# Full DLRM forward kernel: per-table count matrices multiplied by split fp16 embedding tables, both MLPs and the pairwise dot-product stage, with hand-placed semaphores on five engines

A Trainium2 kernel in raw Bass, reviewed for correctness before it was run.

## The reference

~~~python
import numpy as np
import jax
import jax.numpy as jnp
def _softmax(x, axis=-1):
    return jax.nn.softmax(x, axis=axis)
def _gelu(x):
    return jax.nn.gelu(x, approximate=True)
def _silu(x):
    return jax.nn.silu(x)
def _sigmoid(x):
    return jax.nn.sigmoid(x)
def _layernorm(x, axis=-1, eps=1e-05):
    m = jnp.mean(x, axis=axis, keepdims=True)
    v = jnp.var(x, axis=axis, keepdims=True)
    return (x - m) / jnp.sqrt(v + eps)
def _scatter_add(tgt, idx, src, axis=0):
    return tgt.at[idx].add(src)
def _segment_sum(src, seg, n):
    return jax.ops.segment_sum(src, seg, n)
kernel_name = 'mk_rec_standalone_d1_rec_r8_9b014a'
def setup_inputs(seed: int=0):
    np.random.seed(seed)
    _w = jnp.asarray
    def _rec_inputs():
        import jax
        import jax.numpy as jnp
        _rk = jax.random.key(seed)
        r_dense_x = -0.00142785 + 1.00275 * jax.random.normal(jax.random.fold_in(_rk, 1), (2048, 13), jnp.float32)
        r_indices = jax.random.randint(jax.random.fold_in(_rk, 2), (26, 2048, 20), 0, 12500, jnp.int32)
        return (r_dense_x, r_indices)
    r_dense_x, r_indices = _rec_inputs()
    def _L0_rec_setup():
        import jax, jax.numpy as jnp
        import numpy as np
        T_TABLES, N_ROWS, M_SPA = (26, 12500, 64)
        BATCH, L_POOL = (512, 20)
        LN_BOT = [13, 512, 256, 64]
        LN_TOP = [415, 512, 256, 1]
        def _mlp_params(key, ln):
            ws, bs = ([], [])
            for i, (n, m) in enumerate(zip(ln[:-1], ln[1:])):
                kw, kb = jax.random.split(jax.random.fold_in(key, i))
                ws.append((jax.random.normal(kw, (m, n), dtype=jnp.float32) * np.sqrt(2.0 / (m + n))).astype(jnp.float32))
                bs.append((jax.random.normal(kb, (m,), dtype=jnp.float32) * np.sqrt(1.0 / m)).astype(jnp.float32))
            return (ws, bs)
        def _mlp(x, params, sigmoid_last):
            n = len(params)
            for i, (w, b) in enumerate(params):
                x = x @ w.T + b
                x = jax.nn.sigmoid(x) if sigmoid_last and i == n - 1 else jax.nn.relu(x)
            return x
        def _forward(dense_x, tables, indices, bot, top):
            x = _mlp(dense_x, bot, sigmoid_last=False)
            pooled = jax.vmap(lambda tab, ix: jnp.take(tab, ix, axis=0).sum(axis=1))(tables, indices)
            Tcat = jnp.concatenate([x[:, None, :], jnp.transpose(pooled, (1, 0, 2))], axis=1)
            Z = jnp.einsum('bim,bjm->bij', Tcat, Tcat)
            ni = T_TABLES + 1
            li, lj = jnp.tril_indices(ni, k=-1)
            R = jnp.concatenate([x, Z[:, li, lj]], axis=1)
            return _mlp(R, top, sigmoid_last=True)
        key = jax.random.key(seed)
        k_x, k_i, k_t, k_bot, k_top = jax.random.split(key, 5)
        inp = {}
        inp['dense_x'] = jax.random.normal(k_x, (BATCH, LN_BOT[0]), dtype=jnp.float32)
        inp['indices'] = jax.random.randint(k_i, (T_TABLES, BATCH, L_POOL), 0, N_ROWS, dtype=jnp.int64)
        bound = np.sqrt(1.0 / N_ROWS)
        inp['tables'] = jax.random.uniform(k_t, (T_TABLES, N_ROWS, M_SPA), dtype=jnp.float32, minval=-bound, maxval=bound)
        wb, bb = _mlp_params(k_bot, LN_BOT)
        wt, bt = _mlp_params(k_top, LN_TOP)
        for i in range(3):
            inp[f'w_bot{i}'], inp[f'b_bot{i}'] = (wb[i], bb[i])
            inp[f'w_top{i}'], inp[f'b_top{i}'] = (wt[i], bt[i])
        return inp
    _L0_rec_all = _L0_rec_setup()
    _L0_rec_in = {k: v for k, v in _L0_rec_all.items() if k in ('tables', 'w_bot0', 'b_bot0', 'w_bot1', 'b_bot1', 'w_bot2', 'b_bot2', 'w_top0', 'b_top0', 'w_top1', 'b_top1', 'w_top2', 'b_top2')}
    del _L0_rec_all
    return {'r_dense_x': r_dense_x, 'r_indices': r_indices, 'L0_rec_tables': _L0_rec_in['tables'], 'L0_rec_w_bot0': _L0_rec_in['w_bot0'], 'L0_rec_b_bot0': _L0_rec_in['b_bot0'], 'L0_rec_w_bot1': _L0_rec_in['w_bot1'], 'L0_rec_b_bot1': _L0_rec_in['b_bot1'], 'L0_rec_w_bot2': _L0_rec_in['w_bot2'], 'L0_rec_b_bot2': _L0_rec_in['b_bot2'], 'L0_rec_w_top0': _L0_rec_in['w_top0'], 'L0_rec_b_top0': _L0_rec_in['b_top0'], 'L0_rec_w_top1': _L0_rec_in['w_top1'], 'L0_rec_b_top1': _L0_rec_in['b_top1'], 'L0_rec_w_top2': _L0_rec_in['w_top2'], 'L0_rec_b_top2': _L0_rec_in['b_top2']}
def reference(r_dense_x, r_indices, L0_rec_tables, L0_rec_w_bot0, L0_rec_b_bot0, L0_rec_w_bot1, L0_rec_b_bot1, L0_rec_w_bot2, L0_rec_b_bot2, L0_rec_w_top0, L0_rec_b_top0, L0_rec_w_top1, L0_rec_b_top1, L0_rec_w_top2, L0_rec_b_top2):
    import jax
    import jax.numpy as jnp
    def _L0_rec_ref(dense_x, indices, tables, w_bot0, b_bot0, w_bot1, b_bot1, w_bot2, b_bot2, w_top0, b_top0, w_top1, b_top1, w_top2, b_top2):
        import jax, jax.numpy as jnp
        import numpy as np
        T_TABLES, N_ROWS, M_SPA = (26, 12500, 64)
        BATCH, L_POOL = (512, 20)
        LN_BOT = [13, 512, 256, 64]
        LN_TOP = [415, 512, 256, 1]
        def _mlp_params(key, ln):
            ws, bs = ([], [])
            for i, (n, m) in enumerate(zip(ln[:-1], ln[1:])):
                kw, kb = jax.random.split(jax.random.fold_in(key, i))
                ws.append((jax.random.normal(kw, (m, n), dtype=jnp.float32) * np.sqrt(2.0 / (m + n))).astype(jnp.float32))
                bs.append((jax.random.normal(kb, (m,), dtype=jnp.float32) * np.sqrt(1.0 / m)).astype(jnp.float32))
            return (ws, bs)
        def _mlp(x, params, sigmoid_last):
            n = len(params)
            for i, (w, b) in enumerate(params):
                x = x @ w.T + b
                x = jax.nn.sigmoid(x) if sigmoid_last and i == n - 1 else jax.nn.relu(x)
            return x
        def _forward(dense_x, tables, indices, bot, top):
            x = _mlp(dense_x, bot, sigmoid_last=False)
            pooled = jax.vmap(lambda tab, ix: jnp.take(tab, ix, axis=0).sum(axis=1))(tables, indices)
            Tcat = jnp.concatenate([x[:, None, :], jnp.transpose(pooled, (1, 0, 2))], axis=1)
            Z = jnp.einsum('bim,bjm->bij', Tcat, Tcat)
            ni = T_TABLES + 1
            li, lj = jnp.tril_indices(ni, k=-1)
            R = jnp.concatenate([x, Z[:, li, lj]], axis=1)
            return _mlp(R, top, sigmoid_last=True)
        bot = [(w_bot0, b_bot0), (w_bot1, b_bot1), (w_bot2, b_bot2)]
        top = [(w_top0, b_top0), (w_top1, b_top1), (w_top2, b_top2)]
        return _forward(dense_x, tables, indices, bot, top)
    y = _L0_rec_ref(r_dense_x, r_indices, L0_rec_tables, L0_rec_w_bot0, L0_rec_b_bot0, L0_rec_w_bot1, L0_rec_b_bot1, L0_rec_w_bot2, L0_rec_b_bot2, L0_rec_w_top0, L0_rec_b_top0, L0_rec_w_top1, L0_rec_b_top1, L0_rec_w_top2, L0_rec_b_top2)
    return y
_drawn_inputs = setup_inputs
def setup_inputs(seed=0):
    import zlib
    import numpy as np
    out = dict(_drawn_inputs(seed))
    spreads = {}
    factors = {'r_dense_x': 8.0,
     'L0_rec_tables': 8.0,
     'L0_rec_w_bot0': 8.0,
     'L0_rec_b_bot0': 8.0,
     'L0_rec_w_bot1': 8.0,
     'L0_rec_b_bot1': 8.0,
     'L0_rec_w_bot2': 8.0,
     'L0_rec_b_bot2': 6.787,
     'L0_rec_w_top0': 4.116,
     'L0_rec_b_top0': 54.224,
     'L0_rec_w_top1': 5.197,
     'L0_rec_b_top1': 200.0}
    for name, (base, spread) in spreads.items():
        noise = np.random.default_rng([zlib.crc32(name.encode()), seed]).standard_normal(out[name].shape)
        drawn = base * np.exp(spread * noise) if base else spread * noise
        out[name] = jnp.asarray(drawn.astype(out[name].dtype))
    for name, factor in factors.items():
        out[name] = (out[name] * factor).astype(out[name].dtype)
    return out
~~~

## The kernel

A first version; none has passed the check yet.

The kernel replaces the embedding gather with matmuls. For each table it builds a per-sample count of every row from one-hot products, packs three counts into the bytes of one int32, and reads those bytes back as fp8 numbers against a table split into scaled fp16 high and low halves. Counting of the next 512-sample block overlaps summing of the current one, while index placement and table conversion for the next table run on the other engines. The dense MLP runs first in SBUF that the loop later reuses. Gram matrices, the triangle rearrangement and the top MLP follow once every pooled vector is in DRAM.

~~~python
from contextlib import ExitStack
import concourse.bass as bass
from concourse import mybir
ALU = mybir.AluOpType
ACT = mybir.ActivationFunctionType
AX = mybir.AxisListType
F32 = mybir.dt.float32
F16 = mybir.dt.float16
BF16 = mybir.dt.bfloat16
I32 = mybir.dt.int32
F8 = mybir.dt.float8e3
P = 128
QUAD = 32
BANK = 512
ROUND = 1.5 * 2.0 ** 23
HI_EXP = 14
LO_SHIFT = 11
COUNT_UNIT = 2.0 ** 6
EXP_UNIT = 2 ** 23
EXP_MASK = 0x7F800000
TINY = 2.0 ** -100
ABSENT = 1 << 20
def build(nc, dense_x, indices, tables, w_bot, b_bot, w_top, b_top, out):
    T, B, L = indices.shape
    _, ROWS, D = tables.shape
    SLOTS = T + 1
    SPAN = -(-ROWS // P)
    COLS = -(-SPAN // 3)
    SHIFT = SPAN * P - ROWS
    GS = P // L
    GK = GS * L
    GC = GS * COLS
    NB = BANK
    BLOCKS = B // NB
    GROUPS = -(-NB // GS)
    TAIL = NB - (GROUPS - 1) * GS
    UG = 4
    UNITS = -(-GROUPS // UG)
    BPAD = GROUPS * GS
    CHUNKS = 7
    CJ = SPAN // CHUNKS
    assert B % NB == 0 and UNITS % 2 == 0 and BLOCKS % 2 == 0 and SPAN % CHUNKS == 0
    assert 2 * GC <= BANK and L < 32 and GROUPS <= P and 2 * D == P and SLOTS <= QUAD
    NBOT = [dense_x.shape[1]] + [w.shape[0] for w in w_bot]
    NTOP = [w_top[0].shape[1]] + [w.shape[0] for w in w_top]
    NF = NTOP[0]
    FCH = -(-NF // P)
    CHUNK_B = B // NB
    PAIR_ROW = [D + i * (i - 1) // 2 for i in range(SLOTS)]
    assert NF == PAIR_ROW[-1] + SLOTS - 1 and NTOP[3] == 1 and NBOT[3] == D
    rows_flat = tables.rearrange("t n d -> (t n) d")
    pooled_dram = nc.dram_tensor("pooled", [SLOTS, D, B], F32, kind="Internal").ap()
    def units_of(u):
        return range(u * UG, min((u + 1) * UG, GROUPS))
    ctx = ExitStack()
    with ctx:
        def sem(name):
            return ctx.enter_context(nc.semaphore(name))
        weights_in = sem("weights_in")
        consts_ready = sem("consts_ready")
        const_step = sem("const_step")
        turned = sem("turned")
        unturned = sem("unturned")
        bot_mm = sem("bot_mm")
        bot_act = sem("bot_act")
        bot_stored = sem("bot_stored")
        table_loaded = sem("table_loaded")
        idx_loaded = sem("idx_loaded")
        idx_converted = sem("idx_converted")
        idx_turned = sem("idx_turned")
        idx_copied = sem("idx_copied")
        idx_step = sem("idx_step")
        idx_ready = sem("idx_ready")
        idx_adopted = sem("idx_adopted")
        rowmax_part = sem("rowmax_part")
        rowmax_ready = sem("rowmax_ready")
        tabmax_ready = sem("tabmax_ready")
        scale_step = sem("scale_step")
        scale_ready = sem("scale_ready")
        coef_adopted = sem("coef_adopted")
        scaled = sem("scaled")
        hi_ready = sem("hi_ready")
        diff_ready = sem("diff_ready")
        parts_ready = sem("parts_ready")
        pool_waited = sem("pool_waited")
        chunk_used = sem("chunk_used")
        onehots_ready = sem("onehots_ready")
        unit_counted = sem("unit_counted")
        counts_ready = sem("counts_ready")
        block_summed = sem("block_summed")
        acc_free = sem("acc_free")
        lo_taken = sem("lo_taken")
        pooled_ready = sem("pooled_ready")
        pooled_stored = [sem(f"pooled_stored{i}") for i in range(2)]
        slots_in = [sem(f"slots_in{i}") for i in range(2)]
        pads_zeroed = sem("pads_zeroed")
        dense_in = sem("dense_in")
        grams_ready = sem("grams_ready")
        diag_act = sem("diag_act")
        diag_dve = sem("diag_dve")
        pairs_in = sem("pairs_in")
        top_mm = sem("top_mm")
        top_act = sem("top_act")
        out_stored = sem("out_stored")
        def sb(stack, name, shape, dt):
            return stack.enter_context(nc.sbuf_tensor(name, shape, dt))
        ident = sb(ctx, "ident", [P, P], F32)
        iota_cols = sb(ctx, "iota_cols", [P, GC], BF16)
        sample_base = sb(ctx, "sample_base", [P, 1], F32)
        w_top0T = sb(ctx, "w_top0T", [P, FCH, NTOP[1]], F32)
        w_top1T = sb(ctx, "w_top1T", [P, NTOP[1] // P, NTOP[2]], F32)
        w_top2T = sb(ctx, "w_top2T", [P, NTOP[2] // P], F32)
        b_top0c = sb(ctx, "b_top0c", [P, NTOP[1] // P], F32)
        b_top1c = sb(ctx, "b_top1c", [P, NTOP[2] // P], F32)
        b_top2c = sb(ctx, "b_top2c", [1, 1], F32)
        idx_raw = sb(ctx, "idx_raw", [GROUPS, BLOCKS, GK], I32)
        early = ExitStack()
        w_bot0r = sb(early, "w_bot0r", [P, NBOT[1] // P, NBOT[0]], F32)
        w_bot1r = sb(early, "w_bot1r", [P, NBOT[2] // P, NBOT[1]], F32)
        w_bot2r = sb(early, "w_bot2r", [D, NBOT[2]], F32)
        w_top0r = sb(early, "w_top0r", [P, NTOP[1] // P, NF], F32)
        w_top1r = sb(early, "w_top1r", [P, NTOP[2] // P, NTOP[1]], F32)
        xr = sb(early, "xr", [P, B // P, NBOT[0]], F32)
        xT = sb(early, "xT", [NBOT[0], B], F32)
        w_bot0T = sb(early, "w_bot0T", [NBOT[0], NBOT[1]], F32)
        w_bot1T = sb(early, "w_bot1T", [P, NBOT[1] // P, NBOT[2]], F32)
        w_bot2T = sb(early, "w_bot2T", [P, NBOT[2] // P, D], F32)
        b_bot0c = sb(early, "b_bot0c", [P, NBOT[1] // P], F32)
        b_bot1c = sb(early, "b_bot1c", [P, NBOT[2] // P], F32)
        b_bot2c = sb(early, "b_bot2c", [D, 1], F32)
        h_bot0 = sb(early, "h_bot0", [P, NBOT[1] // P, B], F32)
        h_bot1 = sb(early, "h_bot1", [P, NBOT[2] // P, B], F32)
        x_bot = sb(early, "x_bot", [D, B], F32)
        iota_i = sb(early, "iota_i", [P, 1], F32)
        early.close()
        loop = ExitStack()
        counts = [sb(loop, f"counts{i}", [P, COLS, BPAD], I32) for i in range(2)]
        count_bytes = [c[:, :, :].rearrange("p c b -> p (c b)").bitcast(F8).rearrange(
            "p (c b f) -> p c b f", b=BPAD, f=4) for c in counts]
        raw = sb(loop, "raw", [P, SPAN, D], F32)
        parts = sb(loop, "parts", [P, SPAN, 2 * D], F16)
        onehot_p = sb(loop, "onehot_p", [GK, 2 * UG, P], BF16)
        onehot_c = sb(loop, "onehot_c", [GK, 2 * UG, GC], BF16)
        idx_f = sb(loop, "idx_f", [GROUPS, BLOCKS, GK], F32)
        NI = BLOCKS * GROUPS
        idx_t = sb(loop, "idx_t", [GK, NI], F32)
        scratch = sb(loop, "scratch", [GK, NI], F32)
        place_next = sb(loop, "place_next", [GK, 3, NI], F32)
        place = sb(loop, "place", [GK, 3, NI], F32)
        rowmax = sb(loop, "rowmax", [P, CHUNKS + 2], F32)
        scale_tmp = sb(loop, "scale_tmp", [P, 4], F32)
        coef_next = sb(loop, "coef_next", [P, 3], F32)
        coef = sb(loop, "coef", [P, 2], F32)
        lo_sum = sb(loop, "lo_sum", [D, NB], F32)
        pooled = sb(loop, "pooled_sb", [D, 2, NB], F32)
        loop.close()
        late = ExitStack()
        HG = 64
        TILES = NB // (2 * HG)
        slots = [sb(late, f"slots{i}", [P, CHUNK_B, QUAD, HG], F32) for i in range(2)]
        zt = sb(late, "zt", [P, SLOTS, NB], F32)
        feats = sb(late, "feats", [P, FCH, B], F32)
        late.close()
        final = ExitStack()
        sb(final, "_skip", [P, 2 * QUAD * CHUNK_B * HG * 0 + 1], F32)
        h_top0 = sb(final, "h_top0", [P, NTOP[1] // P, B], F32)
        h_top1 = sb(final, "h_top1", [P, NTOP[2] // P, B], F32)
        y = sb(final, "y", [1, B], F32)
        final.close()
        unit_ps = [ctx.enter_context(nc.psum_tensor(f"unit_ps{i}", [P, UG, BANK // 2], F32)) for i in range(2)]
        acc = [ctx.enter_context(nc.psum_tensor(f"acc{i}", [P, BANK], F32)) for i in range(2)]
        idx_ps = ctx.enter_context(nc.psum_tensor("idx_ps", [P, BANK], F32))
        spare = ctx.enter_context(nc.psum_tensor("spare", [P, BANK], F32))
        banks = [unit_ps[i][:, 2 * j:2 * j + 2, :].rearrange("p a b -> p (a b)") for i in range(2) for j in range(2)]
        banks += [acc[0][:, :], acc[1][:, :], idx_ps[:, :], spare[:, :]]
        block = ctx.enter_context(nc.Block())
        turns = []
        for m in range(B // P):
            turns.append((xr[:, m, :], xT[:, m * P:(m + 1) * P]))
        for m in range(NBOT[1] // P):
            turns.append((w_bot0r[:, m, :], w_bot0T[:, m * P:(m + 1) * P]))
        for m in range(NBOT[2] // P):
            for k in range(NBOT[1] // P):
                turns.append((w_bot1r[:, m, k * P:(k + 1) * P], w_bot1T[:, k, m * P:(m + 1) * P]))
        for k in range(NBOT[2] // P):
            turns.append((w_bot2r[:, k * P:(k + 1) * P], w_bot2T[:, k, :]))
        for m in range(NTOP[1] // P):
            for k in range(FCH):
                n = min(P, NF - k * P)
                turns.append((w_top0r[:, m, k * P:k * P + n], w_top0T[0:n, k, m * P:(m + 1) * P]))
        for m in range(NTOP[2] // P):
            for k in range(NTOP[1] // P):
                turns.append((w_top1r[:, m, k * P:(k + 1) * P], w_top1T[:, k, m * P:(m + 1) * P]))
        weight_loads = [
            (xr[:, :, :], dense_x.rearrange("(m p) k -> p m k", p=P)),
            (w_bot0r[:, :, :], w_bot[0].rearrange("(m p) k -> p m k", p=P)),
            (w_bot1r[:, :, :], w_bot[1].rearrange("(m p) k -> p m k", p=P)),
            (w_bot2r[:, :], w_bot[2]),
            (w_top0r[:, :, :], w_top[0].rearrange("(m p) k -> p m k", p=P)),
            (w_top1r[:, :, :], w_top[1].rearrange("(m p) k -> p m k", p=P)),
            (w_top2T[:, :], w_top[2].rearrange("a (m p) -> p (a m)", p=P)),
            (b_bot0c[:, :], b_bot[0].rearrange("(m p) -> p m", p=P)),
            (b_bot1c[:, :], b_bot[1].rearrange("(m p) -> p m", p=P)),
            (b_bot2c[:, :], b_bot[2].rearrange("(m p) -> p m", p=D)),
            (b_top0c[:, :], b_top[0].rearrange("(m p) -> p m", p=P)),
            (b_top1c[:, :], b_top[1].rearrange("(m p) -> p m", p=P)),
            (b_top2c[:, :], b_top[2].rearrange("(m p) -> p m", p=1)),
        ]
        def layer(K, M, wT, src):
            for n in range(B // NB):
                for m in range(-(-M // P)):
                    mm = min(P, M - m * P)
                    terms = []
                    for k in range(-(-K // P)):
                        kk = min(P, K - k * P)
                        terms.append((wT(k, kk, m, mm), src(k, kk, n)))
                    yield m, mm, n, terms
        bot_layers = [
            list(layer(NBOT[0], NBOT[1], lambda k, kk, m, mm: w_bot0T[:, m * P:m * P + mm],
                       lambda k, kk, n: xT[:, n * NB:(n + 1) * NB])),
            list(layer(NBOT[1], NBOT[2], lambda k, kk, m, mm: w_bot1T[:, k, m * P:m * P + mm],
                       lambda k, kk, n: h_bot0[:, k, n * NB:(n + 1) * NB])),
            list(layer(NBOT[2], NBOT[3], lambda k, kk, m, mm: w_bot2T[:, k, :],
                       lambda k, kk, n: h_bot1[:, k, n * NB:(n + 1) * NB])),
        ]
        top_layers = [
            list(layer(NF, NTOP[1], lambda k, kk, m, mm: w_top0T[0:kk, k, m * P:m * P + mm],
                       lambda k, kk, n: feats[0:kk, k, n * NB:(n + 1) * NB])),
            list(layer(NTOP[1], NTOP[2], lambda k, kk, m, mm: w_top1T[:, k, m * P:m * P + mm],
                       lambda k, kk, n: h_top0[:, k, n * NB:(n + 1) * NB])),
            list(layer(NTOP[2], 1, lambda k, kk, m, mm: w_top2T[:, k:k + 1],
                       lambda k, kk, n: h_top1[:, k, n * NB:(n + 1) * NB])),
        ]
        bot_tiles = [(l, *t) for l, tiles in enumerate(bot_layers) for t in tiles]
        top_tiles = [(l, *t) for l, tiles in enumerate(top_layers) for t in tiles]
        mlp_banks = banks[4:8]
        def needed(tiles, i):
            l, n = tiles[i][0], tiles[i][3]
            done = [j for j, t in enumerate(tiles) if t[0] == l - 1 and t[3] == n]
            return done[-1] + 1 if done else 0
        def pieces(i):
            at, j = PAIR_ROW[i], 0
            while j < i:
                n = min(i - j, P - (at + j) % P)
                yield j, n, (at + j) // P, (at + j) % P
                j += n
        NPIECE = sum(1 for i in range(1, SLOTS) for _ in pieces(i))
        GRAMS_PER_BANK = 4
        NBANKS = NB // GRAMS_PER_BANK
        BANKS_PER_TILE = NBANKS // TILES
        HALF_BANKS = BANKS_PER_TILE // 2
        PER_UNIT = 4
        def take_diagonals(eng, copy, b, quarters, done):
            r, half, w = b // BANKS_PER_TILE, b % 2, b % BANKS_PER_TILE // 2
            g0 = r * 2 * HG + half * HG + GRAMS_PER_BANK * w
            eng.wait_ge(grams_ready, b + 1)
            for k in quarters:
                rows = slice(QUAD * k, QUAD * (k + 1))
                src = banks[b % 4].rearrange("p (x k s) -> p x k s", x=GRAMS_PER_BANK, k=CHUNK_B)
                last = copy(zt[rows, :, g0:g0 + GRAMS_PER_BANK].rearrange("p s x -> p x s"),
                            src[rows, :, k, 0:SLOTS])
            last.then_inc(done, 1)
        @block.sync
        def _(sp):
            def load_table(src):
                sp.dma_start(raw[:, :, :], src.rearrange("(p j) d -> p j d", p=P)).then_inc(table_loaded, 16)
            def load_indices(t):
                flat = indices[t].rearrange("b l -> (b l)").rearrange("(k r) -> k r", k=BLOCKS)
                cut = (GROUPS - 1) * GK
                sp.dma_start(idx_raw[0:GROUPS - 1, :, :],
                             flat[:, 0:cut].rearrange("k (g r) -> g k r", r=GK)).then_inc(idx_loaded, 16)
                sp.dma_start(idx_raw[GROUPS - 1:GROUPS, :, 0:TAIL * L],
                             flat[:, cut:NB * L].rearrange("k (g r) -> g k r", g=1)).then_inc(idx_loaded, 16)
            def store_pooled(t, k):
                sp.wait_ge(pooled_ready, BLOCKS * t + k + 1)
                sp.dma_start(pooled_dram[t + 1, :, k * NB:(k + 1) * NB],
                             pooled[:, k % 2, :]).then_inc(pooled_stored[k % 2], 16)
            for dst, src in weight_loads:
                with nc.allow_non_contiguous_dma(reason="small weights and biases"):
                    sp.dma_start(dst, src).then_inc(weights_in, 16)
            sp.wait_ge(const_step, 3)
            load_indices(0)
            sp.wait_ge(bot_stored, 16)
            load_table(rows_flat[0:SPAN * P, :])
            with sp.Fori(0, T - 2) as t:
                sp.wait_ge(idx_converted, t + 1)
                load_indices(t + 1)
                sp.wait_ge(parts_ready, CHUNKS * t + CHUNKS)
                load_table(rows_flat[bass.ds((t + 1) * ROWS, SPAN * P), :])
                for k in range(BLOCKS):
                    store_pooled(t, k)
            t = T - 2
            sp.wait_ge(idx_converted, t + 1)
            load_indices(t + 1)
            sp.wait_ge(parts_ready, CHUNKS * t + CHUNKS)
            load_table(rows_flat[(t + 1) * ROWS - SHIFT:(t + 2) * ROWS, :])
            for k in range(BLOCKS):
                store_pooled(t, k)
            for k in range(BLOCKS):
                store_pooled(T - 1, k)
            for q in range(2):
                sp.wait_ge(pooled_stored[q], 16 * T * BLOCKS // 2)
            sp.dma_start(feats[0:D, 0, :], pooled_dram[0, :, :]).then_inc(dense_in, 16)
            sp.wait_ge(pads_zeroed, 2)
            for r in range(TILES):
                if r >= 2:
                    sp.wait_ge(grams_ready, BANKS_PER_TILE * (r - 1))
                for half in range(2):
                    g0 = r * 2 * HG + half * HG
                    src = pooled_dram.rearrange("s d (k g) -> d s k g", g=NB)
                    for s in range(SLOTS):
                        sp.dma_start(slots[r % 2][half * D:(half + 1) * D, :, s, :],
                                     src[:, s, :, g0:g0 + HG]).then_inc(slots_in[r % 2], 16)
            sp.wait_ge(diag_act, NBANKS)
            sp.wait_ge(diag_dve, NBANKS)
            for i in range(1, SLOTS):
                for j, n, ch, p0 in pieces(i):
                    for k in range(CHUNK_B):
                        sp.dma_start(feats[p0:p0 + n, ch, k * NB:(k + 1) * NB],
                                     zt[QUAD * k + j:QUAD * k + j + n, i, :]).then_inc(pairs_in, 16)
            sp.wait_ge(top_act, len(top_tiles))
            sp.dma_start(out.rearrange("b a -> a b"), y[:, :]).then_inc(out_stored, 16)
            sp.wait_ge(out_stored, 16)
        @block.gpsimd
        def _(pool):
            def await_alone(semaphore, value):
                pool.wait_ge(semaphore, value)
                pool.sem_inc(pool_waited, 1)
            nc.gpsimd.memset(ident[:, :], 0.0).then_inc(const_step, 1)
            nc.gpsimd.iota(iota_cols[:, :], pattern=[[1, GC]], base=0, channel_multiplier=0,
                           allow_small_or_imprecise_dtypes=True).then_inc(consts_ready, 1)
            nc.gpsimd.iota(iota_i[:, :], pattern=[[0, 1]], base=0, channel_multiplier=1,
                           allow_small_or_imprecise_dtypes=True).then_inc(const_step, 1)
            nc.gpsimd.memset(idx_raw[:, :, :], ABSENT).then_inc(const_step, 1)
            pool.wait_ge(const_step, 3)
            nc.gpsimd.affine_select(out=ident[:, :], in_=ident[:, :], compare_op=ALU.not_equal, fill=1.0,
                                    base=0, pattern=[[-1, P]], channel_multiplier=1).then_inc(consts_ready, 1)
            nc.gpsimd.tensor_scalar(iota_i[:, :], iota_i[:, :], -(L - 1) / 2, 1.0 / L,
                                    ALU.add, ALU.mult).then_inc(const_step, 1)
            pool.wait_ge(const_step, 4)
            nc.gpsimd.tensor_scalar(sample_base[:, :], iota_i[:, :], ROUND, -ROUND,
                                    ALU.add, ALU.add).then_inc(consts_ready, 1)
            pool.wait_ge(consts_ready, 3)
            STEPS = 8
            part_i, col_i, weight_i = (place_next[:, i, :] for i in range(3))
            def convert_indices(t, shift):
                await_alone(idx_loaded, 32 * t + 32)
                nc.gpsimd.tensor_scalar(idx_f[:, :, :], idx_raw[:, :, :], float(shift), None,
                                        ALU.add).then_inc(idx_converted, 1)
            def place_indices(t, first=False):
                n = [0]
                def step(ins):
                    n[0] += 1
                    ins.then_inc(idx_step, 1)
                    await_alone(idx_step, STEPS * t + n[0])
                pool.wait_ge(idx_copied, t + 1)
                if not first:
                    pool.wait_ge(idx_adopted, t)
                pool.sem_inc(pool_waited, 1)
                ts, tt = nc.gpsimd.tensor_scalar, nc.gpsimd.tensor_tensor
                step(ts(scratch[:, :], idx_t[:, :], -(SPAN - 1) / 2, 1.0 / SPAN, ALU.add, ALU.mult))
                step(ts(part_i, scratch[:, :], ROUND, -ROUND, ALU.add, ALU.add))
                step(ts(scratch[:, :], part_i, -float(SPAN), 0.0, ALU.mult, ALU.add))
                step(tt(idx_t[:, :], idx_t[:, :], scratch[:, :], ALU.add))
                step(ts(scratch[:, :], idx_t[:, :], -(COLS - 1) / 2, 1.0 / COLS, ALU.add, ALU.mult))
                step(ts(scratch[:, :], scratch[:, :], ROUND, -ROUND, ALU.add, ALU.add))
                step(ts(weight_i.bitcast(I32), scratch[:, :], 8.0 * EXP_UNIT, 127.0 * EXP_UNIT, ALU.mult, ALU.add))
                step(ts(scratch[:, :], scratch[:, :], -float(COLS), 0.0, ALU.mult, ALU.add))
                assert n[0] == STEPS
                nc.gpsimd.tensor_tensor(idx_t[:, :], idx_t[:, :], scratch[:, :], ALU.add).then_inc(idx_ready, 1)
                await_alone(idx_ready, 2 * t + 1)
                nc.gpsimd.tensor_scalar(col_i, idx_t[:, :], float(GS), sample_base[0:GK, :], ALU.mult,
                                        ALU.add).then_inc(idx_ready, 1)
            def table_max(t):
                await_alone(rowmax_ready, t + 1)
                nc.gpsimd.partition_all_reduce(rowmax[:, CHUNKS + 1:CHUNKS + 2], rowmax[:, CHUNKS:CHUNKS + 1], P,
                                               bass.bass_isa.ReduceOp.max).then_inc(tabmax_ready, 1)
            def make_lo(t, q):
                c = slice(q * CJ, (q + 1) * CJ)
                pool.wait_ge(hi_ready, CHUNKS * t + q + 1)
                nc.gpsimd.tensor_tensor(raw[:, c, :], raw[:, c, :], parts[:, c, 0:D],
                                        ALU.subtract).then_inc(diff_ready, 1)
                await_alone(diff_ready, CHUNKS * t + q + 1)
                nc.gpsimd.tensor_scalar(parts[:, c, D:2 * D], raw[:, c, :], 2.0 ** LO_SHIFT, 0.0, ALU.mult,
                                        ALU.add).then_inc(parts_ready, 1)
            def prepare(t, shift, first=False):
                convert_indices(t, shift)
                place_indices(t, first)
                table_max(t)
                for q in range(CHUNKS):
                    make_lo(t, q)
            pool.wait_ge(bot_stored, 16)
            prepare(0, 0, first=True)
            with pool.Fori(0, T - 2) as t:
                prepare(t + 1, 0)
            prepare(T - 1, SHIFT)
            pool.wait_ge(block_summed, BLOCKS * T)
            for q in range(2):
                nc.gpsimd.memset(slots[q][:, :, SLOTS:QUAD, :], 0.0).then_inc(pads_zeroed, 1)
        @block.tensor
        def _(pe):
            pe.wait_ge(consts_ready, 2)
            pe.wait_ge(weights_in, 16 * len(weight_loads))
            for i, (src, dst) in enumerate(turns):
                if i >= 4 * 4 and i % 4 == 0:
                    pe.wait_ge(unturned, i // 4 - 3)
                kp, m = src.shape[0], src.shape[1]
                last = nc.tensor.transpose(banks[i // 4 % 4][0:m, i % 4 * P:i % 4 * P + kp], src,
                                           ident[0:kp, 0:kp])
                if i % 4 == 3 or i == len(turns) - 1:
                    last.then_inc(turned, 1)
            def mlp(tiles, mm_sem, act_sem):
                for i, (l, m, mm, n, terms) in enumerate(tiles):
                    ready = max(needed(tiles, i), i - 3)
                    if ready > 0:
                        pe.wait_ge(act_sem, ready)
                    for k, (w, x) in enumerate(terms):
                        last = nc.tensor.matmul(mlp_banks[i % 4][0:mm, :], w, x, start=(k == 0),
                                                stop=(k == len(terms) - 1))
                    last.then_inc(mm_sem, 1)
            pe.wait_ge(unturned, -(-len(turns) // 4))
            mlp(bot_tiles, bot_mm, bot_act)
            def turn_indices(t, first=False):
                pe.wait_ge(idx_converted, t + 1)
                if not first:
                    pe.wait_ge(idx_copied, t)
                for k in range(BLOCKS):
                    last = nc.tensor.transpose(idx_ps[0:GK, k * GROUPS:(k + 1) * GROUPS], idx_f[:, k, :],
                                               ident[0:GROUPS, 0:GROUPS])
                last.then_inc(idx_turned, 1)
            def count_unit(t, k, u, first=False):
                n = UNITS * (BLOCKS * t + k) + u
                pe.wait_ge(onehots_ready, n + 1)
                if not (first and u < 2):
                    pe.wait_ge(counts_ready, n - 1)
                for g in units_of(u):
                    s, r = g % UG, UG * (u % 2) + g % UG
                    last = nc.tensor.matmul(unit_ps[u % 2][:, s, 0:GC], onehot_p[:, r, :], onehot_c[:, r, :],
                                            start=True, stop=True)
                last.then_inc(unit_counted, 1)
            def await_rows(t, k, j0, j1):
                n = BLOCKS * t + k
                if j0 == 0:
                    pe.wait_ge(counts_ready, UNITS * n + UNITS)
                    pe.wait_ge(acc_free, n + 1)
                for j in range(j0, j1):
                    if k == 0 and j % CJ == 0:
                        pe.wait_ge(parts_ready, CHUNKS * t + j // CJ + 1)
            def sum_rows(t, k, j):
                mm = nc.tensor.matmul(acc[k % 2][:, 0:NB], parts[:, j, :],
                                      count_bytes[k % 2][:, j % COLS, 0:NB, j // COLS],
                                      start=(j == 0), stop=(j == SPAN - 1))
                if j == SPAN - 1:
                    mm.then_inc(block_summed, 1)
                elif k == BLOCKS - 1 and j % CJ == CJ - 1:
                    mm.then_inc(chunk_used, 1)
            def phase(t, k, tn, kn):
                for u in range(UNITS):
                    j1 = SPAN if u == UNITS - 1 else PER_UNIT * (u + 1)
                    await_rows(t, k, PER_UNIT * u, j1)
                    count_unit(tn, kn, u)
                    for j in range(PER_UNIT * u, PER_UNIT * (u + 1)):
                        sum_rows(t, k, j)
                for j in range(PER_UNIT * UNITS, SPAN):
                    sum_rows(t, k, j)
            turn_indices(0, first=True)
            for u in range(UNITS):
                count_unit(0, 0, u, first=True)
            with pe.Fori(0, T - 1) as t:
                phase(t, 0, t, 1)
                turn_indices(t + 1)
                phase(t, 1, t, 2)
                phase(t, 2, t, 3)
                phase(t, 3, t + 1, 0)
            for k in range(BLOCKS - 1):
                phase(T - 1, k, T - 1, k + 1)
            await_rows(T - 1, BLOCKS - 1, 0, SPAN)
            for j in range(SPAN):
                sum_rows(T - 1, BLOCKS - 1, j)
            pe.wait_ge(acc_free, BLOCKS * T + 2)
            for b in range(NBANKS):
                r, half, w = b // BANKS_PER_TILE, b % 2, b % BANKS_PER_TILE // 2
                if b % BANKS_PER_TILE == 0:
                    pe.wait_ge(slots_in[r % 2], 32 * SLOTS * (r // 2 + 1))
                    pe.wait_ge(pads_zeroed, 2)
                if b >= 4:
                    pe.wait_ge(diag_act, b - 3)
                    pe.wait_ge(diag_dve, b - 3)
                tile = slots[r % 2][half * D:(half + 1) * D, :, :, :].rearrange("p k s g -> p g (k s)")
                for x in range(GRAMS_PER_BANK):
                    g = GRAMS_PER_BANK * w + x
                    last = nc.tensor.matmul(banks[b % 4][:, x * P:(x + 1) * P], tile[:, g, :],
                                            tile[:, g, :], start=True, stop=True)
                last.then_inc(grams_ready, 1)
            pe.wait_ge(pairs_in, 16 * NPIECE * CHUNK_B)
            pe.wait_ge(dense_in, 16)
            mlp(top_tiles, top_mm, top_act)
        @block.scalar
        def _(act):
            def activated(l, m, n, outs, biases):
                cols = slice(n * NB, (n + 1) * NB)
                return (outs[l][:, m, cols] if l < 2 else outs[l][:, cols]), biases[l][:, m:m + 1]
            for i, (l, m, mm, n, terms) in enumerate(bot_tiles):
                act.wait_ge(bot_mm, i + 1)
                dst, bias = activated(l, m, n, (h_bot0, h_bot1, x_bot), (b_bot0c, b_bot1c, b_bot2c))
                nc.scalar.activation(dst, mlp_banks[i % 4][0:mm, :], ACT.Relu, bias=bias).then_inc(bot_act, 1)
            act.wait_ge(bot_act, len(bot_tiles))
            act.dma_start(pooled_dram[0, :, :], x_bot[:, :]).then_inc(bot_stored, 16)
            act.wait_ge(bot_stored, 16)
            def scale_chunk(t, q):
                c = slice(q * CJ, (q + 1) * CJ)
                if q == 0:
                    act.wait_ge(scale_ready, t + 1)
                nc.scalar.activation(raw[:, c, :], raw[:, c, :], ACT.Copy,
                                     scale=coef_next[:, 2:3]).then_inc(scaled, 1)
            def make_hi(t, q, first=False):
                c = slice(q * CJ, (q + 1) * CJ)
                act.wait_ge(scaled, CHUNKS * t + q + 1)
                if not first:
                    if q == CHUNKS - 1:
                        act.wait_ge(block_summed, BLOCKS * t)
                    else:
                        act.wait_ge(chunk_used, (CHUNKS - 1) * (t - 1) + q + 1)
                nc.scalar.copy(parts[:, c, 0:D], raw[:, c, :]).then_inc(hi_ready, 1)
            def unpack_unit(t, k, u, first=False):
                n = UNITS * (BLOCKS * t + k) + u
                act.wait_ge(unit_counted, n + 1)
                if u == 0 and not first:
                    act.wait_ge(block_summed, BLOCKS * t + k - 1)
                g = len(units_of(u))
                nc.scalar.copy(
                    counts[k % 2][:, :, u * UG * GS:(u * UG + g) * GS].rearrange("p c (g s) -> p g c s", s=GS),
                    unit_ps[u % 2][:, 0:g, 0:GC].rearrange("p g (c s) -> p g c s", s=GS),
                ).then_inc(counts_ready, 1)
            for q in range(CHUNKS):
                scale_chunk(0, q)
            for q in range(CHUNKS):
                make_hi(0, q, first=True)
            for u in range(UNITS):
                unpack_unit(0, 0, u, first=True)
            with act.Fori(0, T - 1) as t:
                for k in range(1, BLOCKS):
                    for u in range(UNITS):
                        unpack_unit(t, k, u)
                        if k == BLOCKS - 1 and u >= UNITS - 2 * CHUNKS and u % 2:
                            scale_chunk(t + 1, (u - (UNITS - 2 * CHUNKS)) // 2)
                hi_after = {min(UNITS - 1, ((q + 1) * CJ + PER_UNIT - 1) // PER_UNIT + 1): q for q in range(CHUNKS - 1)}
                done = 0
                for u in range(UNITS):
                    unpack_unit(t + 1, 0, u)
                    if u in hi_after:
                        while done <= hi_after[u]:
                            make_hi(t + 1, done)
                            done += 1
                while done < CHUNKS:
                    make_hi(t + 1, done)
                    done += 1
            for k in range(1, BLOCKS):
                for u in range(UNITS):
                    unpack_unit(T - 1, k, u)
            act.wait_ge(block_summed, BLOCKS * T)
            for b in range(NBANKS):
                take_diagonals(act, nc.scalar.copy, b, (0, 1), diag_act)
            for i, (l, m, mm, n, terms) in enumerate(top_tiles):
                act.wait_ge(top_mm, i + 1)
                dst, bias = activated(l, m, n, (h_top0, h_top1, y), (b_top0c, b_top1c, b_top2c))
                func = ACT.Sigmoid if l == 2 else ACT.Relu
                nc.scalar.activation(dst, mlp_banks[i % 4][0:mm, :], func, bias=bias).then_inc(top_act, 1)
        @block.vector
        def _(dve):
            for i, (src, dst) in enumerate(turns):
                if i % 4 == 0:
                    dve.wait_ge(turned, i // 4 + 1)
                kp, m = src.shape[0], src.shape[1]
                last = nc.vector.tensor_copy(dst, banks[i // 4 % 4][0:m, i % 4 * P:i % 4 * P + kp])
                if i % 4 == 3 or i == len(turns) - 1:
                    last.then_inc(unturned, 1)
            def copy_indices(t, first=False):
                dve.wait_ge(idx_turned, t + 1)
                if not first:
                    dve.wait_ge(idx_ready, 2 * t)
                nc.vector.tensor_copy(idx_t[:, :], idx_ps[0:GK, 0:NI]).then_inc(idx_copied, 1)
            def adopt_indices(t, first=False):
                dve.wait_ge(idx_ready, 2 * t + 2)
                if not first:
                    dve.wait_ge(onehots_ready, UNITS * BLOCKS * t)
                nc.vector.tensor_copy(place[:, :, :], place_next[:, :, :]).then_inc(idx_adopted, 1)
                dve.wait_ge(idx_adopted, t + 1)
            def max_chunk(t, q, first=False):
                if q == 0:
                    dve.wait_ge(table_loaded, 16 * t + 16)
                    if not first:
                        dve.wait_ge(tabmax_ready, t)
                nc.vector.tensor_reduce(rowmax[:, q:q + 1], raw[:, q * CJ:(q + 1) * CJ, :], AX.XY, ALU.max,
                                        apply_absolute_value=True).then_inc(rowmax_part, 1)
            def max_rows(t):
                dve.wait_ge(rowmax_part, CHUNKS * t + CHUNKS)
                nc.vector.tensor_reduce(rowmax[:, CHUNKS:CHUNKS + 1], rowmax[:, 0:CHUNKS], AX.X,
                                        ALU.max).then_inc(rowmax_ready, 1)
            def make_scale(t, first=False):
                dve.wait_ge(tabmax_ready, t + 1)
                if not first:
                    dve.wait_ge(coef_adopted, t)
                    dve.wait_ge(scaled, CHUNKS * t)
                ts = nc.vector.tensor_scalar
                ts(scale_tmp[:, 0:1], rowmax[:, CHUNKS + 1:CHUNKS + 2], TINY, None, ALU.max).then_inc(scale_step, 1)
                dve.wait_ge(scale_step, 2 * t + 1)
                ts(scale_tmp[:, 1:2].bitcast(I32), scale_tmp[:, 0:1].bitcast(I32), EXP_MASK, None,
                   ALU.bitwise_and).then_inc(scale_step, 1)
                dve.wait_ge(scale_step, 2 * t + 2)
                ts(coef_next[:, 0:1], scale_tmp[:, 1:2], COUNT_UNIT * 2.0 ** -HI_EXP, None, ALU.mult)
                ts(coef_next[:, 1:2], scale_tmp[:, 1:2], COUNT_UNIT * 2.0 ** -(HI_EXP + LO_SHIFT), None, ALU.mult)
                ts(coef_next[:, 2:3].bitcast(I32), scale_tmp[:, 1:2].bitcast(I32), -1.0,
                   float((2 * 127 + HI_EXP) * EXP_UNIT), ALU.mult, ALU.add).then_inc(scale_ready, 1)
            def adopt_coef(t, first=False):
                dve.wait_ge(scale_ready, t + 1)
                if not first:
                    dve.wait_ge(pooled_ready, BLOCKS * t)
                nc.vector.tensor_copy(coef[:, :], coef_next[:, 0:2]).then_inc(coef_adopted, 1)
                dve.wait_ge(coef_adopted, t + 1)
            def onehot_unit(t, k, u, first=False):
                n = UNITS * (BLOCKS * t + k) + u
                if not (first and u < 2):
                    dve.wait_ge(unit_counted, n - 1)
                for g in units_of(u):
                    r, i = UG * (u % 2) + g % UG, k * GROUPS + g
                    nc.vector.tensor_scalar(onehot_p[:, r, :], iota_cols[0:GK, 0:P], place[:, 0, i:i + 1], None,
                                            ALU.is_equal)
                    last = nc.vector.tensor_scalar(onehot_c[:, r, :], iota_cols[0:GK, :], place[:, 1, i:i + 1],
                                                   place[:, 2, i:i + 1], ALU.is_equal, ALU.mult)
                last.then_inc(onehots_ready, 1)
            def pool_bags(t, k, first=False):
                n = BLOCKS * t + k
                dve.wait_ge(block_summed, n + 1)
                dve.wait_ge(pooled_ready, n)
                nc.vector.tensor_scalar(lo_sum[:, :], acc[k % 2][D:2 * D, 0:NB], coef[D:2 * D, 1:2], None,
                                        ALU.mult).then_inc(lo_taken, 1)
                dve.wait_ge(lo_taken, n + 1)
                dve.wait_ge(pooled_stored[k % 2], 16 * (BLOCKS // 2 * t + k // 2))
                nc.vector.scalar_tensor_tensor(pooled[:, k % 2, :], acc[k % 2][0:D, 0:NB], coef[0:D, 0:1],
                                               lo_sum[:, :], ALU.mult, ALU.add).then_inc(pooled_ready, 1)
                dve.wait_ge(pooled_ready, n + 1)
                nc.vector.sem_inc(acc_free, 1)
            dve.wait_ge(consts_ready, 3)
            dve.wait_ge(bot_stored, 16)
            nc.vector.sem_inc(acc_free, 2)
            copy_indices(0, first=True)
            for q in range(CHUNKS):
                max_chunk(0, q, first=True)
            max_rows(0)
            make_scale(0, first=True)
            adopt_coef(0, first=True)
            adopt_indices(0, first=True)
            for u in range(UNITS):
                onehot_unit(0, 0, u, first=True)
            AFTER = 3
            with dve.Fori(0, T - 1) as t:
                for u in range(UNITS):
                    onehot_unit(t, 1, u)
                for u in range(UNITS):
                    onehot_unit(t, 2, u)
                    if u == AFTER:
                        pool_bags(t, 0)
                        copy_indices(t + 1)
                    if AFTER + 2 <= u < AFTER + 2 + CHUNKS:
                        max_chunk(t + 1, u - AFTER - 2)
                    if u == AFTER + 2 + CHUNKS:
                        max_rows(t + 1)
                for u in range(UNITS):
                    onehot_unit(t, 3, u)
                    if u == AFTER:
                        pool_bags(t, 1)
                        make_scale(t + 1)
                adopt_indices(t + 1)
                for u in range(UNITS):
                    onehot_unit(t + 1, 0, u)
                    if u == AFTER:
                        pool_bags(t, 2)
                pool_bags(t, 3)
                adopt_coef(t + 1)
            for k in range(1, BLOCKS):
                for u in range(UNITS):
                    onehot_unit(T - 1, k, u)
                    if u == AFTER and k >= 2:
                        pool_bags(T - 1, k - 2)
            pool_bags(T - 1, BLOCKS - 2)
            pool_bags(T - 1, BLOCKS - 1)
            for b in range(NBANKS):
                take_diagonals(dve, nc.vector.tensor_copy, b, (2, 3), diag_dve)
_INS = ["r_dense_x", "r_indices", "L0_rec_tables"] + [
    f"L0_rec_{x}_{part}{i}" for part in ("bot", "top") for i in range(3) for x in ("w", "b")]
def kernel(**inputs):
    import numpy as _np
    import concourse.bacc as _bacc
    from concourse import mybir as _mybir
    from concourse.bass_utils import run_bass_kernel_spmd as _run
    nc = _bacc.Bacc("TRN2", target_bir_lowering=False, num_devices=1, dynamic_dma_scratch_size=2048)
    arrays, args = {}, {}
    for name in _INS:
        a = _np.ascontiguousarray(inputs[name])
        arrays[f"in_{name}"] = a
        args[name] = nc.dram_tensor(f"in_{name}", a.shape, _mybir.dt.from_np(a.dtype), kind="ExternalInput").ap()
    B = args["r_dense_x"].shape[0]
    out = nc.dram_tensor("out", (B, 1), _mybir.dt.float32, kind="ExternalOutput").ap()
    def layers(x, part):
        return [args[f"L0_rec_{x}_{part}{i}"] for i in range(3)]
    build(nc, args["r_dense_x"], args["r_indices"], args["L0_rec_tables"], layers("w", "bot"), layers("b", "bot"),
          layers("w", "top"), layers("b", "top"), out)
    r = _run(nc, [arrays], core_ids=[0])
    return r.results[0]["out"]
~~~

## The check

The check is the build for the chip, then a run in the instruction-level simulator with its race detector on. The run must end, and the outputs must be finite and agree with the reference within bounds. The ways it can end:

A. it passes
B. a data race: two accesses to the same memory (SBUF, PSUM or DRAM) that nothing orders, a PSUM bank conflict among them
C. a semaphore race: a wait that different increments can meet, or an increment or clear that is not ordered with a wait and can change what the wait sees
D. deadlock or hang: instructions wait on each other for ever, whether the build finds the cycle, the simulator stops, or the run times out
E. NaN or inf turns up in an output or on the way
F. wrong values: finite, but they differ from the reference by more than the check allows
G. a read of memory that was never written or still holds another tile's data, or an access out of bounds
H. the build refuses the kernel: no space, an operand or instruction that the hardware rules do not allow, or a check of the builder such as low-precision accumulation
I. the chip stops the program with an error

## The review, before the run

Sizes: SPAN=98, COLS=33, GS=6, GK=120, GC=198, GROUPS=86, UNITS=22, BPAD=516, NI=344. All asserts hold.

**Loop semaphores, highest risk**
- One-hot slots: `unit_counted, n - 1` frees the slot of unit n-2. UNITS is even, so parity carries across blocks.
- `unit_ps`: `counts_ready, n - 1` covers unit n-2. PE writes one bank pair while ACT reads the other.
- `counts`: `block_summed, BLOCKS * t + k - 1` means block n-2 has been read.
- `acc`: `acc_free` starts at 2, so `n + 1` requires n-1 `pool_bags`. The final wait of 106 equals 2+104.
- `parts`: PE increments `chunk_used` at j=13,27,…,83, six per table. `make_hi` waits for 6(t-1)+q+1, and chunk 6 waits for `block_summed`. Pool writes the low half only after `hi_ready`.
- `raw`: the reload waits for `parts_ready` 7t+7, after the max, scale, high and low passes.
- `idx_f`, `idx_t`, `place_next`, `place`, `rowmax` and `coef_next` each have a back wait (`idx_copied`, `idx_ready`, `idx_adopted`, `onehots_ready`, `tabmax_ready`, `scaled` with `coef_adopted`).
- `pooled`: `16 * (BLOCKS // 2 * t + k // 2)` counts earlier stores to that half. At most one store is in flight per semaphore. The total is 832.

**Deadlock trace**
- In trip t, `copy_indices(t+1)` needs PE's `turn_indices`, which needs Pool's conversion. That needs only the previous table's low halves and an SP load already issued.
- `scale_chunk(t+1, 0)` at u=9 of block 3 needs `make_scale` at u=3 of the same block.
- `hi_after` gives u=5,8,12,15,19,21. The matching chunks end in PE steps 3,6,10,13,17,20, so ACT never waits on a PE step that needs ACT.
- SP's stores of trip t come after its loads for t+1. No cycle found.

**Overlaid SBUF**
- The early data (about 89 KB) lies under `counts`. ACT's first unpack follows `bot_stored`, and `iota_i` is ordered through `consts_ready`, DVE and PE.
- `slots`, `zt` and `feats` are first written after `block_summed` reaches 104, directly or through `pooled_ready`.
- `h_top0`, `h_top1` and `y` fit inside the finished `slots`.
- `idx_ps` and `acc` pass from the bottom MLP to the loop through `bot_stored`.

**PSUM**
- Single-matmul groups sharing a bank each use `start=True`. This clears written-bits but not data, so it is safe.
- ACT and DVE read the same Gram bank together, but in quadrants 0–1 and 2–3. The Trainium skill's "PSUM — Partial Sum Buffer" page says different quadrants of a bank do not collide.
- Successive Gram banks alternate row halves, so two row tiles never target one bank unsynchronised.

**Shapes and initialisation**
- Group 85 loads 40 entries per block; the rest stay `ABSENT`. 2^20 gives part 10699, which matches no column, and its weight is finite.
- The last table starts 44 rows early and its indices are shifted by 44. The other tables read 44 rows of the next one, with zero counts.
- The pads of `slots` are zeroed. The `pieces` cover rows 64..414 in tril order.

**Numerics**
- The rounding margins are 0.005 and 0.015 of a step, above fp32 error at these sizes.
- Packed counts stay below 2^24. Bytes 0..31 read as float8e3 are linear at 2^-6, which `COUNT_UNIT` undoes.
- Scaled values stay below 2^15, and the low half is at most 16384, so fp16 holds both. `EXP_MASK` is exact in fp32.

**Least trusted**
- SBUF space: about 15.3 KB persistent plus 210.9 KB for the loop is 226,176 bytes with 32-byte padding. With 2,048 of DMA scratch that is 228,224 of 229,376, about 1.1 KB spare against the 224 KiB in the skill's "SBUF — State Buffer" page.
- The other build question is the fp16 stationary operand with a float8e3 moving operand at a 4-byte stride. Nothing shown forbids it.
- Many register-valued waits in the loops, `partition_all_reduce`, and the add-`ROUND` trick's need for fp32 rounding between two ALU ops are smaller risks.

A 0.62, B 0.07, C 0.02, D 0.05, E 0.02, F 0.08, G 0.02, H 0.11, I 0.01
Forecast: A.

## The result

The version passed the check.

## Why

The run shows only that the version passes. No earlier try and no run with a part left out is shown, so the reasons below come from the code, and every slip named is not run.

**Accumulator banks.** PE fills `acc[k % 2]` with 98 matmuls while count matmuls run in between. The counts go to `unit_ps`, in other banks, so their `start=True` cannot clear the written-bits of the open sum. In a shared bank such a clear would have made the next summing matmul overwrite its partial sum instead of adding to it. DVE starts `acc_free` at 2 and adds one per `pool_bags`. `pe.wait_ge(acc_free, n + 1)` therefore demands n-1 finished bags, so block n-2 has left the bank. A start value of 3 would have weakened that wait by one bag. DVE's own order would still have held here, because `pool_bags` for block n-2 stands before the last one-hots of block n, which PE's sum of block n needs.

**Count buffers.** ACT refills `counts[k % 2]` after `act.wait_ge(block_summed, BLOCKS * t + k - 1)`, which means block n-2 is summed. PE reads the buffer after `pe.wait_ge(counts_ready, UNITS * n + UNITS)`, so all 22 units are unpacked.

**ACT against PE in the last block of a table.** In code order, PE's `phase(t, 3, t + 1, 0)` counts unit u and then sums four rows. ACT unpacks the units and places `make_hi` among them. The first six chunks end in PE steps 3, 6, 10, 13, 17 and 20. A PE step s needs unit s-2 unpacked, that is units 1, 4, 8, 11, 15 and 18. `hi_after` places the calls after units 5, 8, 12, 15, 19 and 21, so each wait can be met. A call for chunk 5 before unit 18 would have made ACT wait on a PE step that waits on ACT. The seventh chunk waits on `block_summed` and comes after all 22 units.

**Next table.** `load_table` waits for `parts_ready` at 7t+7, after Pool's last read of `raw`. DVE's `make_scale(t + 1)` stands at unit 3 of block 3. ACT's first `scale_chunk(t + 1, 0)` comes after unit 9 of that block.

**DMA counts.** The two `pooled_stored` semaphores each carry one store at a time, because `pool_bags` waits for the earlier store to that half. The total is 16·26·2 = 832. A `slots` semaphore gets 54 loads, 864 per tile. SP issues tile 2 only after `grams_ready` reaches 32, so the first wait on 864 cannot be met by the second round.

**Overlaid memory.** Early data lies under `counts`, and the loop's users follow `bot_stored`. The late tensors follow `block_summed` at 104.

**Numerics.** Each row count is at most 20, so three packed counts stay below 2^24 and survive fp32. If `float8e3` has three exponent bits, bias 3 and four mantissa bits, bytes 0 to 31 are linear at 2^-6. `COUNT_UNIT` undoes that, and `L < 32` guards it. The scaled table stays below 2^15 and the shifted residue within 16384, so both fit fp16.

**Space and operands.** The build accepted the layout and the fp16 with `float8e3` matmul. The spare of about 1.1 KB is the review's sum and is not confirmed as a figure. The pass also does not settle how much room each wait has.

## On a chip

Counts 1 to 15 would be subnormals under the `float8e3` format assumed above, so the result rests on TensorE keeping them when it reads the count bytes. The pass shows this for the simulator only, and nothing shown settles it for the chip. ACT and DVE read one Gram bank at once in different quadrants, which the Trainium skill's page "PSUM — Partial Sum Buffer" reports as clean on trn2.

## The review in hindsight

The forecast of A was right. The trace of the trip with numbers holds when recounted: the `hi_after` units 5, 8, 12, 15, 19, 21 set against PE steps 3, 6, 10, 13, 17, 20. So does the `acc_free` count of n-1 bags. The first rules out that ACT's `make_hi` waits on a PE step that waits on ACT. The second orders PE's writes of `acc` after DVE's reads, which the order of DVE's own work also does.

The two build doubts, SBUF space and the mixed-dtype matmul with a 4-byte stride, were fairly placed as least trusted. The space sum came out on the accepting side, and the build bore out both.

There are two small gaps. "Bytes 0..31 read as float8e3 are linear at 2^-6" is stated without the format it needs and without noting that the lower half are subnormals, on which every result rests. The review also did not spell out why the first `slots_in` wait cannot be met by the later tile's loads. The `grams_ready` wait in SP's tile loop closes that.

## What to carry to other kernels

Where two engines each interleave two kinds of work, write down for each wait the step that releases it and the latest step of the waiter which that release itself needs, then compare the numbers over a whole trip. When an accumulation stays open while other matmuls run, check that those matmuls use other banks, because a starting matmul clears written-bits over its whole bank in the quadrants it writes. For a semaphore that serves DMAs of several rounds, check that the next round cannot be issued before the earlier wait has passed or the earlier round's DMAs have all completed.
